# A change to a kernel

A Trainium2 kernel in raw Bass. Each change is traced through the code before it is run; then its result is given, and at the end why.

## The inputs

From the reference program:

~~~python
kernel_name = 'mk_macaron_d1_jaxref_r8_0dc3fc'
~~~

The reference program's inputs, by name, type and shape:

~~~text
L0_attn_hidden_states: float32 [16, 256, 128]
L0_attn_Wq: float32 [128, 128]
L0_attn_Wk: float32 [128, 128]
L0_attn_Wv: float32 [128, 128]
L0_attn_Wo: float32 [128, 128]
L0_ffn_gate_w: float32 [8, 128]
L0_ffn_expert_bias: float32 [8]
L0_ffn_w1: float32 [8, 128, 352]
L0_ffn_w2: float32 [8, 352, 128]
L0_ffn_w3: float32 [8, 128, 352]
~~~

## The kernel

This version passes the check below. Parts that the changes do not touch are left out, as marked.

~~~python
from contextlib import ExitStack
import concourse.bass as bass
import numpy as np
from concourse import mybir
P = 128
BATCH, SEQ, D = 16, 256, 128
HEADS, HD = 16, 8
PAIRS = HEADS // 2
EXPERTS, HIDDEN, TOP_K = 8, 352, 2
TILES = BATCH * SEQ // P
HALVES = 2
TH = TILES // HALVES
NB = BATCH // HALVES
NT = TOP_K * TH + EXPERTS - 1
NP = TOP_K * TH // 2
NS = EXPERTS - 1
NL = NP + NS
HC = -(-HIDDEN // P)
HT = HIDDEN - (HC - 1) * P
WROW = 2 * HIDDEN + HC * D
WRING = 4
LN_EPS = 1e-5
FAR = 1e30
TWO_ONES = float(np.uint32(0x3F803F80).view(np.float32))
RG = TH // 4
RING = 4
XR = 16
LEAD = 5
KT = TOP_K * TH
NTERM = 7
STACK = HD * NTERM
ROWS = 64
F32, BF16, I32 = mybir.dt.float32, mybir.dt.bfloat16, mybir.dt.int32
ALU, ACT, AX = mybir.AluOpType, mybir.ActivationFunctionType, mybir.AxisListType
C_ID, C_BEFORE, C_ONES = 0, P, 2 * P
C_REV = 3 * P
C_STEP = C_REV + EXPERTS
C_TILE = C_STEP + TH
C_SEG = C_TILE + NL
C_PART = C_SEG + EXPERTS * TH
C_TOK = C_PART + 1
C_IOTA = C_TOK + KT
C_END = C_IOTA + P
def constants():
# ... lines 45 to 52 left out
    c[:, C_SEG:C_PART] = np.tile(np.arange(TH) > 0, EXPERTS)
# ... lines 54 to 57 left out
def wait(eng, sem, value):
    if value > 0:
        eng.wait_ge(sem, value)
def aside(sides, i):
    for side, ticks, settle in sides:
        advance(side, ticks, i)
        if i == settle:
            for _ in side:
                pass
def advance(side, ticks, i):
    for _ in range(ticks(i)):
        next(side, None)
def build(nc, x, xt, wq, wk, wv, wo, gate, bias, experts, consts, out):
    with ExitStack() as ctx:
        def sb(name, shape, dt=F32):
            return ctx.enter_context(nc.sbuf_tensor(name, shape, dt))
        def sem(name):
            return ctx.enter_context(nc.semaphore(name))
        X = sb("X", [P, TILES, D])
        CT = sb("CT", [P, C_END])
        WR = sb("WR", [P, WRING, WROW])
        GATE = sb("GATE", [P, EXPERTS])
        BIAS = sb("BIAS", [P, EXPERTS])
# ... lines 81 to 107 left out
        over = sb("over", [P, EXPERTS, TH])
        passed = sb("passed", [P, NL, EXPERTS])
        slot_f = sb("slot_f", [P, TOP_K, TH])
        slot = [sb(f"slot{h}", [P, TOP_K, TH], I32) for h in range(HALVES)]
        expert_f = sb("expert_f", [P, NL])
        expert = [sb(f"expert{h}", [P, NL], I32) for h in range(HALVES)]
        rows = sb("rows", [P, TOP_K, TH, D])
        pos, tile_of = sb("pos", [P, KT], I32), sb("tile_of", [P, KT], I32)
# ... lines 116 to 129 left out
        routed_rows = [nc.dram_tensor(f"routed_rows{h}", [TOP_K * TH * P, D], F32).ap() for h in range(HALVES)]
        slots_out = [nc.dram_tensor(f"slots_out{h}", [NT * P, D], F32).ap() for h in range(HALVES)]
        WQ, WK, WV, WO = (sb(n, [P, D]) for n in ("WQ", "WK", "WV", "WO"))
# ... lines 133 to 136 left out
        QS = [sb(f"QS{q}", [P, PAIRS, SEQ], BF16) for q in range(3)]
        KS = [sb(f"KS{q}", [P, PAIRS, SEQ], BF16) for q in range(3)]
        V1 = [sb(f"V1_{q}", [P, 2, HEADS, 32]) for q in range(4)]
        PT = sb("PT", [P, 4, 2, 2, SEQ])
# ... lines 141 to 146 left out
        scratch = nc.dram_tensor("stacks", [2, 2, 2, PAIRS, HD, NTERM, SEQ], BF16).ap()
        banks = ctx.enter_context(nc.psum_tensor("banks", [P, 8, 512], F32))
        PS = [banks[:, b, :] for b in range(8)]
        MAXIMA = (PS[3], PS[4], PS[7])
# ... lines 151 to 170 left out
        GC = 4
# ... lines 172 to 178 left out
        s_mrow = [sem(f"s_mrow{q}") for q in range(3)]
        s_s, s_max, s_nm, s_nmt, s_nmte = (sem(n) for n in ("s_s", "s_max", "s_nm", "s_nmt", "s_nmte"))
        s_sc, s_exp2, s_av, s_ove = (sem(n) for n in ("s_sc", "s_exp2", "s_av", "s_ove"))
        s_ot, s_on, s_ont, s_onte, s_proj, s_add = (sem(n) for n in ("s_ot", "s_on", "s_ont", "s_onte",
                                                                     "s_proj", "s_add"))
        s_wa, s_vzero = sem("s_wa"), sem("s_vzero")
        chain = [0]
        def link(eng, ins):
            chain[0] += 1
            ins.then_inc(s_dve, 1)
            eng.wait_ge(s_dve, chain[0])
        block = ctx.enter_context(nc.Block())
        def norm_stats(eng, h, tiles, mean):
            for t in range(0, TH, 4):
                for i in range(t, t + 4):
                    chain[0] += 1
                    eng.bn_stats(stats6[:, i, :], tiles[:, i, :]).then_inc(s_dve, 1)
                yield
            yield from norm_sums(eng, h, slice(0, TH), mean)
        def norm_sums(eng, h, t, mean):
            eng.wait_ge(s_dve, chain[0])
            link(eng, eng.tensor_tensor(msum[:, t], stats6[:, t, 1], stats6[:, t, 4], ALU.add))
            link(eng, eng.tensor_tensor(mdiff[:, t], stats6[:, t, 1], stats6[:, t, 4], ALU.subtract))
            link(eng, eng.tensor_tensor(var[h][:, t], stats6[:, t, 2], stats6[:, t, 5], ALU.add))
            yield
            link(eng, eng.tensor_scalar(mean, msum[:, t], 0.5, None, ALU.mult))
            link(eng, eng.scalar_tensor_tensor(msq[:, t], mdiff[:, t], 0.25, mdiff[:, t], ALU.mult, ALU.mult))
            link(eng, eng.tensor_scalar(var[h][:, t], var[h][:, t], 1.0 / D, LN_EPS, ALU.mult, ALU.add))
            eng.tensor_tensor(var[h][:, t], var[h][:, t], msq[:, t], ALU.add).then_inc(s_var, 1)
            yield
        def norm_root(eng, n, h, t, rstd):
            yield
            eng.wait_ge(s_pow, n + 1)
            link(eng, eng.tensor_tensor(rr[:, t], rough[h][:, t], rough[h][:, t], ALU.mult))
            link(eng, eng.scalar_tensor_tensor(rr[:, t], rr[:, t], -0.5, var[h][:, t], ALU.mult, ALU.mult))
            link(eng, eng.scalar_tensor_tensor(rstd, rr[:, t], 1.5, rough[h][:, t], ALU.add, ALU.mult))
            yield
        def finish(eng, n, h, *chunks):
            per = TH // GC
            for c in chunks:
                combine_part(eng, h, h, c)
                yield
                for i in range(c * per, (c + 1) * per):
                    eng.wait_ge(s_comb, GC * h + c + 1)
                    chain[0] += 1
                    eng.bn_stats(stats6[:, i, :], X[:, h * TH + i, :]).then_inc(s_dve, 1)
                yield
            t = tiles_of_chunks(*chunks)
            tiles = slice(h * TH + t.start, h * TH + t.stop)
            yield from norm_sums(eng, h, t, amean[:, tiles])
            yield from norm_root(eng, n, h, t, arstd[:, tiles])
        def tiles_of_chunks(*chunks):
            return slice(chunks[0] * TH // GC, (chunks[-1] + 1) * TH // GC)
        def route_norm(eng, n, h):
            yield from norm_stats(eng, h, X[:, h * TH:(h + 1) * TH, :], mean[h][:])
            yield from norm_root(eng, n, h, slice(0, TH), rstd[h][:])
            link(eng, eng.scalar_tensor_tensor(shift[h][:], mean[h][:], -1.0, rstd[h][:], ALU.mult, ALU.mult))
        def route_vector(eng, g, h):
# ... lines 237 to 340 left out
            for c in range(2):
# ... lines 342 to 352 left out
                yield
            for first, last, end in ((0, NP, last_pair), (NP, NL, last_single)):
                ne = [P, last - first, EXPERTS]
                link(eng, eng.tensor_tensor(passed[:, first:last, :],
# ... lines 357 to 371 left out
        def raw_logits(eng, h, where):
            eng.wait_ge(s_xtr[h], 16)
            flat = rows[:].rearrange("p k t d -> p (k t d)")
            for i in range(TH):
                c = EXPERTS * (i + 1 - h)
                last = eng.matmul(where[:, c:c + EXPERTS], flat[:, (h * TH + i) * P:(h * TH + i + 1) * P], GATE[:],
                                  start=True, stop=True)
            if h == 0:
                eng.wait_ge(s_const, 32)
                last = eng.matmul(where[:, 0:EXPERTS], ones, GATE[:], start=True, stop=True)
            last.then_inc(s_lg, 1)
        def route_tensor(eng, g):
# ... lines 384 to 386 left out
            if g == 2:
                eng.wait_ge(s_max, 2 * PAIRS * BATCH)
            wait(eng, s_lge, min(g + 1, 2))
            wait(eng, s_lgread, 2 * g)
# ... lines 391 to 424 left out
        def rows_store(eng, h, i):
            t = i % TH
            eng.dma_start(routed_rows[h].rearrange("(t p) d -> p t d", p=P)[:, i - 3:i + 1, :],
                          xn[:, t - 3:t + 1, :]).then_inc(s_xn[t // 4], 16)
        def root_gpsimd(eng, n, h, t=slice(0, TH)):
            eng.wait_ge(s_var, n + 1)
            eng.tensor_tensor(rough[h][:, t], var[h][:, t], half_power[:, t], ALU.pow).then_inc(s_pow, 1)
        def load_of(i):
            g, j = i // NL, i % NL
            if j % 3 == 2:
                return g, NP + j // 3, 1, (2 * NP + j // 3) * P
            l = j - (j + 1) // 3
            return g, l, 2, 2 * l * P
        def landed(i):
            return 16 * sum(load_of(k)[2] for k in range(i % XR, i + 1, XR))
        def stored(i):
            return 16 * sum(load_of(k)[2] for k in range(i % RING, i + 1, RING))
        def gathers_in(eng, g):
            h = g % HALVES
            eng.wait_ge(s_idx, g + 1)
            for c in range(RG):
                eng.wait_ge(s_xn[c], 16 * TOP_K * (g + 1))
            for i in range(g * NL, (g + 1) * NL):
                _, l, w, row = load_of(i)
                wait(eng, s_xt, i - XR + 1)
# ... lines 450 to 455 left out
        def gathers_out(eng, g):
            for n in range(KT):
                gather_out(eng, g, n)
                yield
        def gather_out(eng, g, n):
            h, t, k = g % HALVES, n // TOP_K, n % TOP_K
            if n == 0:
                eng.wait_ge(s_lg, 2)
                for r in range(RING):
                    eng.wait_ge(s_st[r], stored((g + 1) * NL - 1 - (((g + 1) * NL - 1 - r) % RING)))
            if n % (KT // GC) == 0:
                wait(eng, s_comb, GC * (g - 1) + n * GC // KT + 1)
            eng.indirect_dma_start(rows[:, k, t, :], None, slots_out[h],
                                   bass.IndirectOffsetOnAxis(ap=slot[h][:, k, t:t + 1], axis=0))\
               .then_inc(s_gath[h][t * GC // TH], 16)
        def combine_part(eng, g, h, c):
            per = TH // GC
            eng.wait_ge(s_gath[h][c], 16 * TOP_K * per * (g // HALVES + 1))
            a, b = (rows[:, k, c * per:(c + 1) * per, :] for k in range(TOP_K))
            xc = X[:, h * TH + c * per:h * TH + (c + 1) * per, :]
            link(eng, eng.tensor_tensor(a, a, b, ALU.add))
            eng.scalar_tensor_tensor(xc, a, 0.5, xc, ALU.mult, ALU.add).then_inc(s_comb, 1)
        def combine(eng, g, h):
            for c in range(GC):
                combine_part(eng, g, h, c)
                yield
        def expert_sync(eng, first, last, *sides):
            lag = 2
            def weights(i):
                g, l, w, row = load_of(i)
                if l == 0:
                    eng.wait_ge(s_expert, g + 1)
                e = eng.value_load(expert[g % HALVES][0:1, l:l + 1], min_val=0, max_val=EXPERTS - 1)
                wait(eng, s_y, i - WRING + 1)
                eng.dma_start(WR[:, i % WRING, :], experts[bass.ds(e, 1), :, :].squeeze(0))\
                   .then_inc(s_wl[i % WRING], 16)
            def rows_out(i):
                g, l, w, row = load_of(i)
                eng.wait_ge(s_ye, i + 1)
                for a in range(w):
                    eng.dma_start(slots_out[g % HALVES][row + a * P:row + (a + 1) * P, :], ye[:, i % RING, a, :])\
                       .then_inc(s_st[i % RING], 16)
# ... lines 498 to 503 left out
        def expert_tensor(eng, first, last, *sides, between=()):
            def turn(i):
                g, l, w, row = load_of(i)
                eng.wait_ge(s_xe[i % XR], landed(i))
                wait(eng, s_xte, i)
                for a in range(w):
                    done = eng.transpose(PS[0][:, a * P:(a + 1) * P], xe[:, i % XR, a, :], ident)
                done.then_inc(s_xt, 1)
# ... lines 512 to 531 left out
            def down(i):
# ... lines 533 to 536 left out
                for a in range(w):
                    for c in range(HC):
                        k = P if c < HC - 1 else HT
                        done = eng.matmul(PS[1][:, a * D:(a + 1) * D],
                                          hidT[0:k, i % 2, (c * w + a) * P:(c * w + a + 1) * P],
# ... lines 542 to 555 left out
            def turned(i):
                g, l, w, row = load_of(i)
                eng.wait_ge(s_xt, i + 1)
                wait(eng, s_u3, i - 1)
                eng.copy(xeT[:, i % 2, 0:w * P], PS[0][:, 0:w * P]).then_inc(s_xte, 1)
# ... lines 561 to 594 left out
        def maxima_of(n, u):
            m, pair = n + 1 + (u >= 3), (u + 5) % PAIRS
            return (m, pair) if 1 <= m < BATCH else None
        def turn_normed(eng, m, bank):
            for i in range(2):
                last = eng.transpose(bank[:, i * P:(i + 1) * P], xa[:, i, :], ident)
            last.then_inc(s_at, 1)
        def queries_keys(eng, m, bank):
            eng.wait_ge(s_ate, m + 1)
            for part, w in enumerate((WQ, WK)):
                last = eng.matmul(bank[:, part * SEQ:(part + 1) * SEQ], w[:], xaT[:], start=True, stop=True)
            last.then_inc(s_qk, 1)
        def value_rows(eng, m, bank):
            eng.wait_ge(s_res, m + 1)
            for kt in range(2):
                last = eng.matmul(bank[:, kt * P:(kt + 1) * P], xaT[:, kt * P:(kt + 1) * P], WV[:],
                                  start=True, stop=True)
            last.then_inc(s_v, 1)
        def copy_turned(eng, m, bank):
            eng.wait_ge(s_at, m + 1)
            wait(eng, s_v, m)
            eng.copy(xaT[:], bank[:, 0:SEQ]).then_inc(s_ate, 1)
        def split_high(eng, m, bank):
            eng.wait_ge(s_qk, m + 1)
            if m >= 2:
                eng.wait_ge(s_wr[m % 2], 64 * (m // 2))
            eng.copy(split[m % 2][:, :, 0, :], bank[:, :].rearrange("p (s n) -> p s n", s=2)).then_inc(s_hi, 1)
        def split_middle(eng, m):
            eng.wait_ge(s_res, m + 1)
            eng.copy(split[m % 2][:, :, 1, :], resid[:, :, :]).then_inc(s_mid, 1)
        def copy_values(eng, m, bank):
            eng.wait_ge(s_v, m + 1)
            wait(eng, s_av, PAIRS // 2 * (m - 3))
            eng.copy(V1[m % 4][:, :, :, 0:HD],
                     bank[:, 0:2 * P].rearrange("p (k a d) -> p k a d", k=2, d=HD)).then_inc(s_ve, 1)
        def split_rest(eng, m, bank):
            eng.wait_ge(s_hi, m + 1)
            wait(eng, s_lo, m)
            eng.tensor_tensor(resid[:], bank[:, :].rearrange("p (s n) -> p s n", s=2),
                              split[m % 2][:, :, 0, :], ALU.subtract).then_inc(s_res, 1)
        def split_low(eng, m):
            eng.wait_ge(s_mid, m + 1)
            eng.tensor_tensor(split[m % 2][:, :, 2, :], resid[:], split[m % 2][:, :, 1, :],
                              ALU.subtract).then_inc(s_lo, 1)
        def largest(eng, f):
            pair, e = f // 2 % PAIRS, f % 2
            eng.wait_ge(s_s, f + 1)
            eng.tensor_reduce(mx[:, :, e, pair], maxima_bank(f)[:, :].rearrange("p (q n) -> p q n", q=2),
                              AX.X, ALU.max).then_inc(s_max, 1)
        def maxima_bank(f):
            return PS[7] if f < 2 * PAIRS else MAXIMA[f % 3]
        def prologue_tensor(eng):
            for m in range(2):
                if m == 0:
                    eng.wait_ge(s_wa, 64)
                    eng.wait_ge(s_vzero, 14)
                    eng.wait_ge(s_lgread, 2 * HALVES)
                else:
                    eng.wait_ge(s_ve, m)
                eng.wait_ge(s_xa, 2 * (m + 1))
# ... lines 655 to 665 left out
        def prologue_scalar(eng):
            for m in range(2):
                copy_turned(eng, m, PS[7])
                yield
                split_high(eng, m, PS[7])
                yield
                split_middle(eng, m)
                copy_values(eng, m, PS[7])
                yield
# ... lines 675 to 687 left out
        def prologue_sync(eng):
            split_out(eng, 0)
            yield
            stack(eng, 0, 0)
            yield
            split_out(eng, 1)
            yield
            stack(eng, 0, 1)
            yield
            for c in range(2):
                stack(eng, 1, c)
                yield
        def attention_tensor(eng, side, ticks):
            for n in range(-1, BATCH + 1):
                ahead, nxt, now, done = (0 <= n + 3 < BATCH, 0 <= n + 1 < BATCH, 0 <= n < BATCH, 0 <= n - 1 < BATCH)
                for u in range(PAIRS):
                    if now and u == 0:
                        eng.wait_ge(s_mrow[n % 3], 32 * (n // 3 + 1))
                    for k in range(2):
                        largest = largest_scores(eng, maxima_of(n, u), k)
                        scores = head_scores(eng, n, u, k) if now else iter(())
                        for _ in range(2):
                            next(largest, None)
# ... lines 711 to 741 left out
                    if done and u in (4, 5):
                        qt = u - 4
                        eng.wait_ge(s_ove, 2 * n)
                        if u == 4:
                            eng.wait_ge(s_ve, min(n + 4, BATCH))
                            eng.wait_ge(s_nmte, min(n + 2, BATCH))
                            wait(eng, s_add, n - 1)
                        else:
                            eng.wait_ge(s_on, 2 * n - 1)
                        for c in range(HEADS // 4):
# ... lines 752 to 765 left out
        def turn_raw(eng, m):
            eng.wait_ge(s_add, m + 1)
            eng.wait_ge(s_ve, min(m + 5, BATCH))
            eng.wait_ge(s_nmte, min(m + 3, BATCH))
            for i in range(2):
                last = eng.transpose(PS[6][:, SEQ + i * P:SEQ + (i + 1) * P], X[:, 2 * m + i, :], ident)
            last.then_inc(s_rt, 1)
        def gate_raw(eng, m):
            eng.wait_ge(s_rte, m + 1)
            eng.wait_ge(s_res, min(m + 6, BATCH))
            for i in range(2):
                c = SEQ + i * EXPERTS
                last = eng.matmul(PS[6][:, c:c + EXPERTS], xrT[:, i * P:(i + 1) * P], GATE[:], start=True, stop=True)
            last.then_inc(s_lg, 1)
        def largest_scores(eng, todo, e):
# ... lines 781 to 784 left out
            if pair % 4 == 0 and e == 0:
                eng.wait_ge(s_stack[q][pair // 4], 64 * (m // 3 + 1))
            wait(eng, s_max, f if f < 2 * PAIRS else max(f - 2, 2 * PAIRS))
            rows = slice(ROWS * e, ROWS * e + STACK)
            eng.matmul(maxima_bank(f)[:, 0:SEQ], QS[q][rows, pair, 0:P], KS[q][rows, pair, :], start=True, stop=True)
# ... lines 790 to 793 left out
        def head_scores(eng, n, u, k):
            e, q, f = 1 - k, n % 3, 2 * (PAIRS * n + u) + k
            wait(eng, s_exp2, f - 2)
            rows = slice(ROWS * e, ROWS * e + STACK + 2)
            eng.matmul(PS[f % 3][:, 0:SEQ], KS[q][rows, u, 0:P], QS[q][rows, u, :], start=True, stop=True)
            yield
            eng.matmul(PS[f % 3][:, SEQ:2 * SEQ], KS[q][rows, u, P:2 * P], QS[q][rows, u, :],
                       start=True, stop=True).then_inc(s_sc, 1)
            yield
        def values(eng, n, g):
            eng.wait_ge(s_exp2, 2 * (PAIRS * n + 2 * g + 2))
            if g == 0:
                eng.wait_ge(s_ve, n + 1)
# ... lines 807 to 815 left out
        def attention_scalar(eng, side, ticks):
            for n in range(-1, BATCH + 1):
                ahead, nxt, now, done = (0 <= n + 3 < BATCH, 0 <= n + 1 < BATCH, 0 <= n < BATCH, 0 <= n - 1 < BATCH)
                for u in range(PAIRS):
                    if now:
                        wait(eng, s_av, PAIRS // 2 * n + u // 2 - 1)
                        for k in range(2):
                            f = 2 * (PAIRS * n + u) + k
                            eng.wait_ge(s_sc, f + 1)
                            eng.activation(PT[:, u % 4, 1 - k].rearrange("p t n -> p (t n)"), PS[f % 3], ACT.Exp,
                                           scale=scale).then_inc(s_exp2, 1)
                    if u == 1 and done:
                        read_values(eng, n - 1, 1)
                    if u == 5 and now:
                        read_values(eng, n, 0)
                    if u == 0 and ahead:
                        copy_turned(eng, n + 3, PS[6])
                    if u == 0 and n >= 2:
                        raw_turned(eng, n - 2)
                    if u == 1 and ahead:
                        split_high(eng, n + 3, PS[6])
                    if u == 2 and ahead:
                        split_middle(eng, n + 3)
                        copy_values(eng, n + 3, PS[6])
                    if u == 2 and n >= 2:
                        raw_read(eng, n - 2)
                    if u == 3 and nxt:
                        eng.wait_ge(s_nmt, n + 2)
                        if n >= 0:
                            eng.wait_ge(s_mrow[n % 3], 32 * (n // 3 + 1))
                        eng.copy(nmT[:], PS[6][0:4 * PAIRS, :].bitcast(BF16)[:, 0:SEQ]).then_inc(s_nmte, 1)
                    if u == 6 and done:
                        eng.wait_ge(s_ont, n)
                        wait(eng, s_proj, n - 1)
                        eng.copy(onT[:], PS[6][:, 0:SEQ]).then_inc(s_onte, 1)
                    advance(side, ticks, PAIRS * n + u)
        def raw_turned(eng, m):
            eng.wait_ge(s_rt, m + 1)
            eng.wait_ge(s_lg, m + 2)
            eng.copy(xrT[:], PS[6][:, SEQ:2 * SEQ]).then_inc(s_rte, 1)
        def raw_read(eng, m):
            eng.wait_ge(s_lg, m + 3)
            c = EXPERTS * (1 + 2 * m)
            eng.copy(raw[:, c:c + 2 * EXPERTS], PS[6][:, SEQ:SEQ + 2 * EXPERTS]).then_inc(s_lge, 1)
        def read_values(eng, n, i):
            eng.wait_ge(s_av, PAIRS // 2 * n + 2 * (i + 1))
            wait(eng, s_ot, 2 * n)
            eng.copy(oT[:, 2 * i:2 * i + 2, :].rearrange("p c n -> p (c n)"), PS[5][:, :]).then_inc(s_ove, 1)
        def normed_pair(eng, n):
            wait(eng, s_at, n)
            for i in range(2):
                t = 2 * n + i
                eng.tensor_scalar(xa[:, i, :], X[:, t, :], amean[:, t:t + 1], arstd[:, t:t + 1],
                                  ALU.subtract, ALU.mult).then_inc(s_xa, 1)
        def attention_vector(eng, *sides):
            normed_pair(eng, 2)
            for n in range(-1, BATCH + 1):
                ahead, nxt, now, done = (0 <= n + 3 < BATCH, 0 <= n + 1 < BATCH, 0 <= n < BATCH, 0 <= n - 1 < BATCH)
                for u in range(PAIRS):
                    if u == 2 and ahead:
                        split_rest(eng, n + 3, PS[6])
                    todo = maxima_of(n, u)
                    if todo is not None:
                        m, pair = todo
                        for e in range(2):
                            f = 2 * (PAIRS * m + pair) + e
                            if pair == 0 and e == 0:
                                wait(eng, s_nm, m)
                            largest(eng, f)
                    if u == 2 and ahead:
                        split_low(eng, n + 3)
                    if u == 2 and nxt:
                        eng.wait_ge(s_max, 2 * PAIRS * (n + 2))
                        wait(eng, s_nmt, n + 1)
                        m4 = mx[:].rearrange("p q e r -> p q (e r)")
                        n4 = nm[:].rearrange("p q (t m) -> p q t m", t=2)
                        link(eng, eng.tensor_scalar(n4[:, :, 0, :], m4, -1.0, None, ALU.mult))
                        eng.scalar_tensor_tensor(n4[:, :, 1, :], m4, -1.0, n4[:, :, 0, :], ALU.mult,
                                                 ALU.subtract).then_inc(s_nm, 1)
                    if u in (4, 5) and done:
                        qt = u - 4
                        eng.wait_ge(s_ot, 2 * n - 1 + qt)
                        sums = PS[6][:, :].rearrange("p (a c) -> p a c", c=32)
                        link(eng, eng.reciprocal(rsum[:, qt, :], sums[:, :, HD]))
                        wait(eng, s_ont, n - 1)
                        eng.tensor_tensor(on[:, qt, :].rearrange("p (a d) -> p a d", d=HD), sums[:, :, 0:HD],
                                          rsum[:, qt, :].unsqueeze(2).to_broadcast([P, HEADS, HD]),
                                          ALU.mult).then_inc(s_on, 1)
                    if u == 6 and 0 <= n + 4 < BATCH:
                        normed_pair(eng, n + 4)
                    if u == 7 and done:
                        eng.wait_ge(s_proj, n)
                        xb = X[:, 2 * n - 2:2 * n, :]
                        eng.tensor_tensor(xb, PS[6][:, 0:SEQ].rearrange("p (q n) -> p q n", q=2), xb,
                                          ALU.add).then_inc(s_add, 1)
                    aside(sides, PAIRS * n + u)
        def attention_sync(eng):
            for n in range(-1, BATCH):
                if 2 <= n + 2 < BATCH:
                    stack(eng, n + 2, 0)
                    stack(eng, n + 2, 1)
                if 0 <= n + 1 < BATCH:
                    m = n + 1
                    eng.wait_ge(s_nmte, m + 1)
                    for t in range(2):
                        eng.dma_start(QS[m % 3][STACK + t:STACK + t + ROWS + 1:ROWS],
                                      nmT[2 * PAIRS * t:2 * PAIRS * (t + 1), :]).then_inc(s_mrow[m % 3], 16)
                if n + 3 < BATCH:
                    split_out(eng, n + 3)
        def split_out(eng, m):
            w = m % 2
            eng.wait_ge(s_lo, m + 1)
            if m >= 2:
                for c in range(2):
                    eng.wait_ge(s_stack[(m - 2) % 3][c], 64 * ((m - 2) // 3 + 1))
            flat = scratch[w].rearrange("s e r d t n -> s (e r d) t n")
            for s, reps in ((0, 2), (1, 3)):
                parts = 6 // reps
                eng.dma_start(flat[s, :, 0:6, :].rearrange("c (a b) n -> c a (b n)", a=reps),
                              split[w][:, s, 0:parts, :].rearrange("c b n -> c (b n)").unsqueeze(1)
                              .to_broadcast([P, reps, parts * SEQ])).then_inc(s_wr[w], 16)
            eng.dma_start(flat[0, :, 6, :], split[w][:, 0, 0, :]).then_inc(s_wr[w], 16)
            eng.dma_start(flat[1, :, 6, :], split[w][:, 1, 2, :]).then_inc(s_wr[w], 16)
        def stack(eng, m, c):
            q, w = m % 3, m % 2
            eng.wait_ge(s_wr[w], 64 * (m // 2 + 1))
            wait(eng, s_sc, 2 * (PAIRS * (m - 3) + 4 * (c + 1)))
            pairs = slice(4 * c, 4 * c + 4)
            for e in range(2):
                for side, dst in ((0, QS[q]), (1, KS[q])):
                    eng.dma_start(dst[ROWS * e:ROWS * e + STACK, pairs, :],
                                  scratch[w, side, e, pairs].rearrange("r d t n -> (d t) r n"))\
                       .then_inc(s_stack[q][c], 16)
        def expert_gpsimd(eng, g, root, ahead, first, second, results, roots=()):
            ins, more, outs = gathers_in(eng, g), gathers_in(eng, g + 1), gathers_out(eng, g)
            for n in range(ahead):
                if n == 4:
                    root_gpsimd(eng, root, 1)
                next(ins)
            for j in range(2 * NL):
                wait(eng, s_xt, g * NL + j + 1)
                for load, n, c in roots:
                    if j == load:
                        root_gpsimd(eng, n, 0, tiles_of_chunks(c))
                for _ in range(first(j)):
                    next(ins, None)
                for _ in range(second(j)):
                    next(more, None)
                for _ in range(results(j)):
                    next(outs, None)
            for _ in more:
                pass
            return outs
        def spread(*parts):
            return lambda j: sum(counts[j % len(counts)] for start, end, *counts in parts if start <= j < end)
        VECTOR = (15, 0, 3, 3, 3, 15, 3, 3, 3, 2, 1, 1, 1, 19, 0, 1)
        SCALAR = (0, 17, 0, 0, 0, 0, 24, 3, 4, 3, 3, 4, 3, 3, 4, 2)
        TENSOR = (0, 0, 0, 0, 0, 39, 0, 0, 0, 0, 0, 33, 0, 2)
        AHEAD_TENSOR = 10 * (0,) + (1, 1, 0, 0, 0) + 8 * (1,)
        AHEAD_TENSOR_MID = 10 * (0,) + (1, 1, 1, 1, 0) + 8 * (1,)
        AHEAD_SCALAR = 10 * (0,) + (1, 1, 0, 0)
        AHEAD_SCALAR_MID = 10 * (0,) + (1, 1, 1, 1)
        AHEAD_VECTOR = 7 * (0,) + (2, 2, 3, 1, 1, 1, 1, 0) + 8 * (2,)
        FINISH_VECTOR = 18 * (0,) + (1, 1, 1, 1, 2)
        def in_loads(first, loads):
            return lambda i: int(first <= i < first + loads)
        def by_load(g, table):
            return lambda i: table[i - g * NL] if 0 <= i - g * NL < len(table) else 0
        def late(g, ticks, *loads):
            return lambda i: ticks * int(i - g * NL in loads)
        def in_attention(i):
            return 4 * int(i >= PAIRS * (BATCH - 2) + 2)
        def from_step(first):
            return lambda i: int(i >= first)
        @block.sync
        def _(sp):
            xv = x.rearrange("(t p) d -> p t d", p=P)
            for part, c in enumerate((slice(0, TH // 2), slice(TH // 2, TH))):
                sp.dma_start(X[:, c, :], xv[:, c, :]).then_inc(s_x[part], 16)
            sp.dma_start(CT[:], consts).then_inc(s_const, 16)
            sp.dma_start(BIAS[:], bias.partition_broadcast(P)).then_inc(s_const, 16)
            sp.dma_start(X[:, TH:TILES, :], xv[:, TH:TILES, :]).then_inc(s_x[2], 16)
            for w, a in ((WQ, wq), (WK, wk), (WV, wv), (WO, wo)):
                sp.dma_start(w[:], a).then_inc(s_wa, 16)
            for i in range(3, KT, 4):
                sp.wait_ge(s_xr, i + 1)
                rows_store(sp, 0, i)
            ov = out.rearrange("(t p) d -> p t d", p=P)
            expert_sync(sp, 0, HALVES * NL, (prologue_sync(sp), in_loads(NL + 14, 6), -1))
            attention_sync(sp)
            expert_sync(sp, HALVES * NL, 2 * HALVES * NL)
            for h in range(HALVES):
                for c in range(GC):
                    tiles = slice(h * TH + c * TH // GC, h * TH + (c + 1) * TH // GC)
                    sp.wait_ge(s_comb, GC * (HALVES + h) + c + 1)
                    sp.dma_start(ov[:, tiles, :], X[:, tiles, :]).then_inc(s_out, 16)
            sp.wait_ge(s_out, 16 * HALVES * GC)
        @block.gpsimd
        def _(pool):
            pool.memset(half_power[:], -0.5).then_inc(s_half, 1)
            pool.wait_ge(s_half, 1)
            for q in range(3):
                for e in range(2):
                    pool.memset(KS[q][ROWS * e + STACK // 32 * 32:ROWS * (e + 1)].rearrange("p r n -> p (r n)")
                                .bitcast(F32), TWO_ONES).then_inc(s_vzero, 1)
                    pool.wait_ge(s_vzero, 2 * q + e + 1)
            for q in range(4):
                pool.memset(V1[q][:, :, :, HD:32], 0.0).then_inc(s_vzero, 1)
            pool.wait_ge(s_vzero, 10)
            for q in range(4):
                pool.memset(V1[q][:, :, :, HD:HD + 1], 1.0).then_inc(s_vzero, 1)
            pool.wait_ge(s_vzero, 14)
            root_gpsimd(pool, 0, 0)
            outs = expert_gpsimd(pool, 0, 1, 12, spread((0, 14, 2)),
                                 spread((16, NL + 3, 2), (NL + 6, NL + 14, 1), (NL + 14, 2 * NL, 2)),
                                 spread((NL + 3, NL + 5, 3), (NL + 5, NL + 6, 2), (NL + 6, NL + 14, 1)),
                                 ((NL + 9, 2, 0), (2 * NL - 1, 3, 1)))
            for n in range(KT // 2, KT):
                wait(pool, s_max, n if n < 3 * KT // 4 else 2 * n - 3 * KT // 4)
                next(outs)
                if n == 3 * KT // 4 + 3:
                    root_gpsimd(pool, 4, 0, tiles_of_chunks(2))
            root_gpsimd(pool, 5, 0, tiles_of_chunks(3))
            outs = gathers_out(pool, 1)
            for n in range(KT):
                wait(pool, s_exp2, PAIRS * (n // (KT // 2)) * PAIRS + 2 * (n % (KT // 2)))
                next(outs)
                if n % (KT // 2) == KT // 2 - 1:
                    c = n // (KT // 2) * 2
                    root_gpsimd(pool, 6 + n // (KT // 2), 1, tiles_of_chunks(c, c + 1))
            root_gpsimd(pool, 8, 0)
            outs = expert_gpsimd(pool, 2, 9, 8, spread((0, 2, 3), (2, 15, 2)),
                                 spread((16, NL + 3, 3, 3, 2), (NL + 3, 2 * NL, 1)),
                                 spread((NL + 3, NL + 15, 1, 1, 2), (NL + 15, 2 * NL, 2)))
            for _ in outs:
                pass
            for _ in gathers_out(pool, 3):
                pass
        @block.scalar
        def _(act):
            turned_x = rows[:].rearrange("p k t d -> p (k t d)")
            half = TH * P
            act.dma_start(GATE[:], gate).then_inc(s_gate, 16)
            act.dma_start(turned_x[:, 0:half], xt[:, 0:half]).then_inc(s_xtr[0], 16)
            act.dma_start(turned_x[:, half:], xt[:, half:]).then_inc(s_xtr[1], 16)
            act.wait_ge(s_lg, 1)
            act.copy(raw[:, 0:EXPERTS * (TH + 1)], PS[7][:, 0:EXPERTS * (TH + 1)]).then_inc(s_lge, 1)
            side = route_scalar(act, 0)
            for _ in range(17):
                next(side)
            act.wait_ge(s_lg, 2)
            act.copy(raw[:, EXPERTS * (TH + 1):], PS[0][:, 0:EXPERTS * TH]).then_inc(s_lge, 1)
            for _ in side:
                pass
            ahead = prologue_scalar(act)
            expert_scalar(act, 0, HALVES * NL, (route_scalar(act, 1), by_load(0, SCALAR), NL - 2),
                          (ahead, by_load(1, AHEAD_SCALAR), -1), between=((ahead, by_load(1, AHEAD_SCALAR_MID), -1),))
            side = route_scalar(act, 2)
            attention_scalar(act, side, in_attention)
            raw_turned(act, BATCH - 1)
            raw_read(act, BATCH - 1)
            for _ in side:
                pass
            expert_scalar(act, HALVES * NL, 2 * HALVES * NL, (route_scalar(act, 3), by_load(2, SCALAR), 3 * NL - 2))
        @block.tensor
        def _(pe):
            pe.wait_ge(s_gate, 16)
            raw_logits(pe, 0, PS[7])
            raw_logits(pe, 1, PS[0])
            for _ in route_tensor(pe, 0):
                pass
            pe.wait_ge(s_lge, 2)
            ahead = prologue_tensor(pe)
            expert_tensor(pe, 0, HALVES * NL, (route_tensor(pe, 1), by_load(0, TENSOR), NL - 2),
                          (ahead, by_load(1, AHEAD_TENSOR), -1), between=((ahead, by_load(1, AHEAD_TENSOR_MID), -1),))
            for _ in ahead:
                pass
            pe.wait_ge(s_ye, HALVES * NL)
            side = route_tensor(pe, 2)
            attention_tensor(pe, side, in_attention)
            turn_raw(pe, BATCH - 1)
            gate_raw(pe, BATCH - 1)
            for _ in side:
                pass
            pe.wait_ge(s_exp2, 2 * PAIRS * BATCH)
            pe.wait_ge(s_ove, 2 * BATCH)
            pe.wait_ge(s_add, BATCH)
            pe.wait_ge(s_lge, BATCH + 2)
            expert_tensor(pe, HALVES * NL, 2 * HALVES * NL, (route_tensor(pe, 3), by_load(2, TENSOR), 3 * NL - 2))
        @block.vector
        def _(dve):
            side = route_norm(dve, 0, 0)
            for part in range(2):
                dve.wait_ge(s_x[part], 16)
                next(side)
                next(side)
            next(side)
            next(side)
            dve.wait_ge(s_const, 32)
            link(dve, dve.tensor_copy(identb[:], ident))
            link(dve, dve.tensor_copy(tokb[:], CT[:, C_TOK:C_IOTA]))
            link(dve, dve.tensor_copy(count[:], CT[:, C_IOTA:C_END].unsqueeze(2).to_broadcast([P, P, KT])))
            for _ in side:
                pass
            for _ in route_vector(dve, 0, 0):
                pass
            dve.wait_ge(s_x[2], 16)
            second = chained(route_norm(dve, 1, 1), route_vector(dve, 1, 1))
            for _ in range(7):
                next(second)
            ahead = chained(finish(dve, 2, 0, 0), prologue_vector(dve))
            done = finish(dve, 3, 0, 1)
            expert_vector(dve, 0, HALVES * NL,
                          (second, by_load(0, VECTOR), NL - 2),
                          (done, by_load(1, FINISH_VECTOR), -1), (ahead, by_load(1, AHEAD_VECTOR), -1))
            for _ in ahead:
                pass
            for _ in done:
                pass
            side = chained(route_norm(dve, 8, 0), route_vector(dve, 2, 0))
            attention_vector(dve, (finish(dve, 4, 0, 2), lambda i: 2 * int(2 <= i <= 4), 5),
                             (finish(dve, 5, 0, 3), from_step(PAIRS + 2), 2 * PAIRS + 5),
                             (finish(dve, 6, 1, 0, 1), from_step(2 * PAIRS + 7), 4 * PAIRS),
                             (finish(dve, 7, 1, 2, 3), from_step(6 * PAIRS + 7), 8 * PAIRS),
                             (side, in_attention, PAIRS * (BATCH + 1) - 1))
            for _ in side:
                pass
            dve.wait_ge(s_add, BATCH)
            second = chained(route_norm(dve, 9, 1), route_vector(dve, 3, 1))
            for _ in range(7):
                next(second)
            done = combine(dve, 2, 0)
            expert_vector(dve, HALVES * NL, 2 * HALVES * NL,
                          (second, by_load(2, VECTOR), 3 * NL - 2),
                          (done, late(3, 1, 12, 17, 22), -1))
            for _ in done:
                pass
            for _ in combine(dve, 3, 1):
                pass
def chained(*programs):
    for p in programs:
        yield from p
def kernel(L0_attn_hidden_states, L0_attn_Wq, L0_attn_Wk, L0_attn_Wv, L0_attn_Wo, L0_ffn_gate_w,
           L0_ffn_expert_bias, L0_ffn_w1, L0_ffn_w2, L0_ffn_w3):
    import concourse.bacc as bacc
    from concourse.bass_utils import run_bass_kernel_spmd
    def turned(w):
        return np.ascontiguousarray(np.asarray(w).T)
    def by_parity(w):
        w = np.asarray(w).reshape(PAIRS, 2, HD, D)
        return np.ascontiguousarray(w.transpose(3, 1, 0, 2).reshape(D, D))
    def by_expert(w1, w2, w3):
        w1, w2, w3 = (np.asarray(w) for w in (w1, w2, w3))
        rows = np.zeros((EXPERTS, P, WROW), np.float32)
        rows[:, :, 0:HIDDEN] = w1
        rows[:, :, HIDDEN:2 * HIDDEN] = w3
        for c in range(HC):
            part = w2[:, c * P:(c + 1) * P, :]
            rows[:, 0:part.shape[1], 2 * HIDDEN + c * D:2 * HIDDEN + (c + 1) * D] = part
        return rows
    arrays = {
        "x": np.ascontiguousarray(L0_attn_hidden_states).reshape(BATCH * SEQ, D),
        "xt": turned(np.asarray(L0_attn_hidden_states).reshape(BATCH * SEQ, D)),
        "wq": by_parity(L0_attn_Wq), "wk": by_parity(L0_attn_Wk),
        "wv": turned(L0_attn_Wv), "wo": turned(L0_attn_Wo),
        "gate": turned(L0_ffn_gate_w), "bias": np.ascontiguousarray(L0_ffn_expert_bias),
        "experts": by_expert(L0_ffn_w1, L0_ffn_w2, L0_ffn_w3), "consts": constants(),
    }
    nc = bacc.Bacc("TRN2", target_bir_lowering=False, num_devices=1)
    aps = {n: nc.dram_tensor(f"in_{n}", a.shape, mybir.dt.from_np(a.dtype), kind="ExternalInput").ap()
           for n, a in arrays.items()}
    out = nc.dram_tensor("out_0", [BATCH * SEQ, D], F32, kind="ExternalOutput").ap()
    build(nc, *aps.values(), out)
    r = run_bass_kernel_spmd(nc, [{f"in_{n}": a for n, a in arrays.items()}], core_ids=[0])
    return r.results[0]["out_0"].reshape(BATCH, SEQ, D)
~~~

## The check

Each version is built for the chip and then run in the instruction-level simulator with its race detector on. The run must end, and the outputs must be finite and agree with the reference within bounds. A version can fail by a data race, a semaphore race, a deadlock, NaN or inf, wrong values, a read of memory that it has not written, or a refusal by the build. The simulator fills memory that was never written with NaN and refuses most reads of bytes that still belong to an earlier tile. The race detector takes semaphore waits and drains, with what follows from them, as order. Queue order serves between TensorE's matmuls and transposes, except in the row-tile case below; on another engine it does not order a compute instruction's write after an earlier compute instruction's read, whatever the distance. It also counts as data races, when nothing orders them, two engines on one PSUM bank and 32-partition quadrant, reads included; two matmuls from different row tiles of one tiling mode into one bank and quadrant; and two Pool instructions in which different Q7 cores both read or both write the same 16 partitions, the cores being counted from each operand's start partition. A wait on an engine's compute instruction covers its earlier compute instructions. Most reads of SBUF or PSUM bytes last written under another tensor's name are refused, padding included.

## Change 1, to the kernel above

~~~diff
--- before.py
+++ after.py
@@ -1027,18 +1027,19 @@
             pool.wait_ge(s_vzero, 14)
             root_gpsimd(pool, 0, 0)
             outs = expert_gpsimd(pool, 0, 1, 12, spread((0, 14, 2)),
-                                 spread((16, NL + 3, 2), (NL + 6, NL + 14, 1), (NL + 14, 2 * NL, 2)),
-                                 spread((NL + 3, NL + 5, 3), (NL + 5, NL + 6, 2), (NL + 6, NL + 14, 1)),
+                                 spread((16, NL + 3, 2), (NL + 6, NL + 14, 1), (NL + 14, NL + 20, 2)),
+                                 spread((NL + 3, NL + 5, 3), (NL + 5, NL + 6, 2), (NL + 6, NL + 14, 1),
+                                        (NL + 20, 2 * NL, 2)),
                                  ((NL + 9, 2, 0), (2 * NL - 1, 3, 1)))
-            for n in range(KT // 2, KT):
-                wait(pool, s_max, n if n < 3 * KT // 4 else 2 * n - 3 * KT // 4)
+            for n in range(KT // 2 + 6, KT):
+                wait(pool, s_max, 2 * (n - PAIRS))
                 next(outs)
                 if n == 3 * KT // 4 + 3:
                     root_gpsimd(pool, 4, 0, tiles_of_chunks(2))
             root_gpsimd(pool, 5, 0, tiles_of_chunks(3))
             outs = gathers_out(pool, 1)
             for n in range(KT):
-                wait(pool, s_exp2, PAIRS * (n // (KT // 2)) * PAIRS + 2 * (n % (KT // 2)))
+                wait(pool, s_exp2, PAIRS * (3, PAIRS)[n // (KT // 2)] + 2 * (n % (KT // 2)))
                 next(outs)
                 if n % (KT // 2) == KT // 2 - 1:
                     c = n // (KT // 2) * 2
@@ -1135,7 +1136,7 @@
             side = chained(route_norm(dve, 8, 0), route_vector(dve, 2, 0))
             attention_vector(dve, (finish(dve, 4, 0, 2), lambda i: 2 * int(2 <= i <= 4), 5),
                              (finish(dve, 5, 0, 3), from_step(PAIRS + 2), 2 * PAIRS + 5),
-                             (finish(dve, 6, 1, 0, 1), from_step(2 * PAIRS + 7), 4 * PAIRS),
+                             (finish(dve, 6, 1, 0, 1), from_step(3 * PAIRS + 4), 4 * PAIRS + 5),
                              (finish(dve, 7, 1, 2, 3), from_step(6 * PAIRS + 7), 8 * PAIRS),
                              (side, in_attention, PAIRS * (BATCH + 1) - 1))
             for _ in side:
~~~

### Trace

**Step 1: the hunks.**
- Hunk 1a: in the first `expert_gpsimd`, the last part of `second` ends at NL + 20 instead of 2 * NL. It touches `more` (the `gathers_in` of g=1) on the Pool queue.
- Hunk 1b: `results` gains `(NL + 20, 2 * NL, 2)`. It touches the g=0 `gathers_out`: `rows`, `slot[0]`, `s_gath[0]`.
- Hunk 1c: the following loop starts at KT // 2 + 6, and its pacing wait becomes `wait(pool, s_max, 2 * (n - PAIRS))`. It touches `s_max`, and through queue order `root_gpsimd(pool, 4, ...)` and `s_pow`.
- Hunk 1d: the g=1 gathers are paced by `PAIRS * (3, PAIRS)[...] + 2 * (n % 16)` on `s_exp2`.
- Hunk 2: `finish(dve, 6, 1, 0, 1)` starts at step 3 * PAIRS + 4 and settles at 4 * PAIRS + 5.

Numbers: TH=16, KT=32, NL=23, PAIRS=8, GC=4, BATCH=16.

**Step 2: `more`.** Are loads lost? The old parts give 20 (j=16..25), 8 (j=29..36) and 18 (j=37..45) ticks. The new last part is j=37..42, so 12, for a total of 40. Part of `gathers_in` is left out, so its yields per load cannot be read. However, `for _ in more: pass` drains whatever remains, so nothing can be dropped. That closes it.

**Step 3: `outs` count.** The old parts give 2×3 (j=26,27), 2 (j=28) and 8 (j=29..36), which is 16, matching the old loop start of 16. The new part is j=43,44,45 with 2 each, so 22. The new loop starts at 16 + 6 = 22. `gathers_out` yields once per n, so `next(outs)` at n=22 issues gather 22. The labels agree.

**Step 4: are gathers 16..21 safe earlier?** They write `rows[:, k, t, :]` for t=8..10. Earlier readers of `rows` among the printed lines are the `raw_logits` matmuls, and `gather_out` waits `s_lg` ≥ 2 at n=0. The rows of `slots_out[0]` are covered at n=0 by the `s_st` waits over all four rings. At n=16 the `s_comb` wait value is 4·(−1) + 2 + 1 = −1, so none is emitted. No earlier combine touches chunk 2. Safe on the printed lines.

**Step 5: the `s_max` wait, Pool side.**
- n=22: 28. n=23: 30. n=24: 32. n=27: 38. n=31: 46.
- Before the change, n=27 waited for 2·27 − 24 = 30.
- Right after gather 27 comes `if n == 3 * KT // 4 + 3: root_gpsimd(pool, 4, 0, tiles_of_chunks(2))`. In Pool program order it now sits behind `s_max` ≥ 38.
- `s_pow` before it: root 0, root 1 (n == 4 in `ahead`), root 2 (j=32) and root 3 (j=45), so 4. Root 4 makes it 5.

**Step 6: who raises `s_max`, and when.** Only `largest` on the vector engine increments it, once per f. The attention phase begins with m=1, pair=0, f=16, so 16 stand before it. The left-out `prologue_vector` is not needed to fix this: the printed `eng.wait_ge(s_max, 2 * PAIRS * (n + 2))` at n=−1, u=2 asks for 16 before any attention maximum.

`maxima_of`: m = n + 1 + (u >= 3), pair = (u + 5) % 8.
- n=−1, u=0..2: m=0, none. u=3..7: m=1, pairs 0..4, ten increments, total 26.
- n=0, u=0,1,2: pairs 5,6,7 of m=1, total 32. The wait at u=2 for 2·8·2 = 32 agrees.
- u=3: m=2, pair 0, total 34. u=4: 36. u=5: 38.

So 38 is reached only by the `largest` calls of step i=5.

**Step 7: when does the vector engine need root 4?** Is it before step 5's maxima? The side is `(finish(dve, 4, 0, 2), lambda i: 2 * int(2 <= i <= 4), 5)`: two ticks at i=2, 3 and 4, then a drain at 5. `aside` runs at the end of each step. The generator's resumptions are:
1. i=2: `combine_part`, waiting `s_gath[0][2]` ≥ 16·2·4 = 128. This needs gathers 16..23, and gather 23 needs `s_max` ≥ 30. The total is 32 here, so it is met.
2. i=2: wait on `s_comb`, four `bn_stats`, yield.
3. i=3: first part of `norm_sums`, yield.
4. i=3: second part, increment of `s_var`, yield.
5. i=4: the bare `yield` that opens `norm_root`.
6. i=4: `eng.wait_ge(s_pow, n + 1)` with n=4, so 5.

The sixth resumption lands at i=4, not at the settle step. The vector queue has then issued 36 increments of `s_max`. It waits for `s_pow` = 5, which only root 4 supplies. Root 4 is behind the Pool wait for 38, and the 37th and 38th increments are behind the vector's own wait. That is a cycle. Before the change the Pool wait was 30, already met at i=2.

**Step 8: can another path break the cycle?** Could `s_pow` reach 5 otherwise? Roots 5 to 9 come later in Pool order than root 4. Could another engine add to `s_max`? Every printed use outside `largest` is a wait, and the vector blocks do not branch at run time. The Trainium skill's hang-debugging page lists an unsatisfiable set of semaphore waits as a usual cause of a kernel-level hang, and this set does not depend on timing.

**Step 9: chunk 3.** `finish(dve, 5, ...)` starts at i=10 and needs gathers up to n=31, `s_max` ≥ 46. After i=9 the total is 46, and after i=10 it is 48. That pacing would fit if reached.

**Step 10: `s_exp2` and hunk 2.** For n=0..15 the waits run 24..54. The value 54 needs the exponential f=53, attention step 26. `finish(dve, 6, ...)` now starts at 28, takes chunk 0 at 28 and chunk 1 at 30, and waits `s_pow` at step 35, before settling at 37. The scalar engine at n=3, u=0 needs `s_rt` ≥ 2, hence `s_add` ≥ 2, which the vector gives at step 23, before step 28. For n=16..31 the values 64..94 are unchanged. This pair of edits fits together.

**Step 11: weighing.** The shifted gathers, the drained loads and the `s_exp2` pacing close. The new `s_max` schedule does not: Pool waits for 38 before root 4, while the vector engine waits for root 4 with only 36 issued. No race or wrong value is found ahead of it. The forecast is a hang, certain on every schedule, early in the attention phase.

Verdict before the run: it deadlocks (chance of passing: 3 in 100).

### Result

The version deadlocked.

~~~text
DeadlockException: Deadlock detected!
simulate(): machine quiescent with 17 timeline(s) still parked — deadlock:
  Core 0: PL waits for DVE, DVE waits for PL.
  Core 0: PL is stuck at I-2511 (RegisterMove, just before kernel.py:468): s_max (Sem198) is 36 and must be >= 38. DVE I-11632 (TensorReduce, kernel.py:642) would add 1, but comes 4 instructions after I-11625, where DVE is stuck; 219 more instructions would add to it.
  Core 0: DVE is stuck at I-11625 (TensorTensor, kernel.py:212): s_pow (Sem112) is 4 and must be >= 5. PL I-2514 (TensorTensor, kernel.py:431) would add 1, but comes 
~~~

## Trying a fix

Step 7 found this: `s_max` is 36 and must be 38 on PL, `s_pow` is 4 and must be 5 on DVE; the second waiter's line is cut. Root 4 must precede gather 27. Moving it there keeps the new gather pacing and every vector tick.

~~~diff
--- before.py
+++ after.py
@@ -1035,5 +1035,5 @@
                 wait(pool, s_max, 2 * (n - PAIRS))
                 next(outs)
-                if n == 3 * KT // 4 + 3:
+                if n == 3 * KT // 4 + 2:
                     root_gpsimd(pool, 4, 0, tiles_of_chunks(2))
             root_gpsimd(pool, 5, 0, tiles_of_chunks(3))
~~~

Root 4 now follows gather 26, whose wait is 36. Step 4 issues that total before its side reaches `s_pow` 5, and `s_var` 5 comes at step 3, so both waits close. Gather 27 then waits for 38, which step 5 supplies; gather 31 gets 46 at step 9, before step 10. The margin at root 4 is exact but does not depend on timing. A fault hidden later, around the `s_exp2` pacing, is the remaining risk and looks small. Chance of passing: 91 in 100.

The patched version passed the check.

The run confirms that the cycle is gone and that the later pacing, `s_exp2` included, brings no second fault; it was not run on a chip. The patch cures the fault and keeps the change whole; root 4 is only released one gather earlier.

"Root 4 must precede gather 27" is too strong. Moving the ticks in `lambda i: 2 * int(2 <= i <= 4)` to steps 3 to 5 would also put the `s_pow` wait behind step 5's maxima. No run tried that.

## Why change 1 failed

The deciding rule, from the code, is that a wait holds everything behind it on its queue, here on the Pool and vector queues at once. Before the change, the wait ahead of root 4 was already met in step 1, three steps before the vector engine needed that root.

A chip would hang too: the waits are the program's own, and the skill's hang page lists unsatisfiable waits as a cause. Not run on a chip.

The trace in hindsight. Step 7 decided it, with the count of step 6; the failing run's message bears out both, and with them the starting count that step 6 inferred from a printed wait without the left-out `prologue_vector`. Step 2 rested on the printed drain loop, since part of `gathers_in` is left out. The early gathers of step 4 and the pacing of step 10 are the same in the patched version, so its run raises no fault there. The failing run stopped before testing step 9; the patched version keeps those waits and passed.

To carry over. When a pacing wait on one queue is raised, list what sits behind it there. Check that the engine supplying the awaited count does not wait, directly or through another queue, for one of those instructions before it reaches that count.
